# A change to a kernel

A Trainium2 kernel in raw Bass. Each change is traced through the code before it is run; then its result is given, and at the end why.

## The inputs

The reference program's inputs, by name, type and shape:

~~~text
x: float32 [8, 512, 256]
itok_B_0_7: int32 [8]
condB_tauraws: float32 [8]
cond_256: float32 [8, 64]
condB_bn2: float32 [8]
cond_1024: float32 [8, 256]
L0_cond_weight: float32 [8, 256, 256]
L0_cond_bias: float32 [8, 256]
L0_attn_Wq: float32 [256, 256]
L0_attn_Wk: float32 [256, 256]
L0_attn_Wv: float32 [256, 256]
L0_attn_Wo: float32 [256, 256]
L0_attn_G1: float32 [256, 16]
L0_attn_G2: float32 [16, 256]
L0_attn_gamma: float32 [256]
L0_attn_beta: float32 [256]
L0_attn_theta: float32 [16, 1, 16]
L0_cond2_tau_ctx: float32 []
L0_cond2_Wg: float32 [256, 512]
L0_cond2_bg: float32 [256]
L0_cond2_Wn1: float32 [64, 256]
L0_cond2_bn1: float32 [64]
L0_cond2_Wsoma: float32 [256, 256]
L0_cond2_bsoma: float32 [256]
L0_cond2_Wtemp: float32 [256, 256]
L0_cond2_btemp: float32 [256]
L0_cond2_Wout: float32 [256, 256]
L0_cond2_gamma: float32 [256]
L0_cond2_beta: float32 [256]
L0_ffn_w_gate: float32 [1024, 256]
L0_ffn_w_up: float32 [1024, 256]
L0_ffn_w_down: float32 [256, 1024]
~~~

## The kernel

This version passes the check below. Parts that the changes do not touch are left out, as marked.

~~~python
import concourse.bass as bass
from concourse import mybir
from contextlib import ExitStack
import numpy as np
NB, NT, CH = 8, 512, 256
NJ = 4
P = 128
# ... lines 8 to 15 stand in the diff
BP = {}
_off = 0
for _n, _w in (("theta", 256), ("tau", 9), ("ga", 256), ("ba", 256), ("gc", 256), ("bc", 256), ("blend", 2048)):
    BP[_n] = (_off, _off + _w)
    _off += _w
BPN = _off
CP = {}
_off = 0
for _n, _w in (("ident", 128), ("mask", 128), ("diff", 128), ("smask", 256), ("ncol", 4), ("tail", 1), ("pexp", 512)):
    CP[_n] = (_off, _off + _w)
    _off += _w
CPN = _off
class Tok:
    def __init__(self, sem, value, at=0.0):
        self.sem, self.value, self.at = sem, value, at
class Queue:
    def __init__(self, sem, strict, lag):
        self.sem, self.strict, self.lag = sem, strict, lag
        self.rate = 2.1 if lag == 0.2 else 1.0
        self.count, self.items, self.seen, self.clock = 0, [], {}, 0.0
    def wait(self, *toks):
        for t in toks:
# ... lines 38 to 40 left out
            if self.seen.get(t.sem, 0) < t.value:
                self.seen[t.sem] = t.value
                self.items.append(lambda e, t=t: e.wait_ge(t.sem, t.value))
    def op(self, waits, *fns):
        if self.strict and self.count:
            self.wait(Tok(self.sem, self.count))
        self.wait(*waits)
        for f, cost in fns:
            self.clock += cost * self.rate
        for f, cost in fns[:-1]:
            self.items.append(f)
        self.count += 1
        last = fns[-1][0]
        self.items.append(lambda e: last(e).then_inc(self.sem, 1))
        return Tok(self.sem, self.count, self.clock + self.lag)
    def dma(self, waits, sem, value, fn):
        self.wait(*waits)
        self.items.append(lambda e: fn(e).then_inc(sem, 16))
        return Tok(sem, value, self.clock + 3.0)
class Bank:
    def __init__(self, ap):
        self.ap, self.free = ap, []
class Ring:
    def __init__(self, banks):
        self.banks = banks
    def take(self):
        b = min((b for b in self.banks if b.free is not None), key=lambda b: max([t.at for t in b.free], default=0.0))
        w, b.free = b.free, None
        return b, w
def build(nc, x, xT, condW, ids, wpack, wqkv, bpack, cpack, ffnw, out):
# ... lines 71 to 74 left out
    ctx = ExitStack()
    with ctx:
        def sb(name, shape, dt=f32):
            return ctx.enter_context(nc.sbuf_tensor(name, shape, dt))
        def sem(name):
            return ctx.enter_context(nc.semaphore(name))
        W = sb("W", [P, WPN])
        B = sb("B", [P, BPN])
        C = sb("C", [P, CPN])
        PX = C[0:32, CP["pexp"][0]:CP["pexp"][1]].rearrange("p (j t) -> p j t", j=4)
        IDS = sb("IDS", [1, NB], i32)
        WQ = sb("WQ", [P, 2, 1024])
        CS = sb("CS", [P, NJ, 512])
        L = sb("L", [P, 8, P])
        UBL = sb("UBL", [32, CH])
        END = sb("END", [P, 8])
        LA = sb("LA", [P, 16])
        ALC = sb("ALC", [P, 1])
        ONES = sb("ONES", [P, P])
        EPS = sb("EPS", [P, 2])
        HB = sb("HB", [P, 6])
        FW = sb("FW", [P, 3, 2048], bf16)
        WS = sb("WS", [P, 8])
# ... lines 98 to 101 left out
        TH = sb("TH", [P, 2, 512])
# ... lines 103 to 105 left out
        QP = sb("QP", [P, 2, 512])
        KP = sb("KP", [P, 2, 512])
# ... lines 108 to 117 left out
        X1 = sb("X1", [P, 3, NJ, CH])
        X1T = sb("X1T", [P, 2, 2, NT])
        CT = sb("CT", [P, 2, NT])
        WGT = sb("WGT", [P, 2, NT])
        GT = WGT
        H1 = sb("H1", [65, NT])
        MT = sb("MT", [P, 32])
        MOD = sb("MOD", [P, 2, NJ, 8])
        AP_ = sb("AP_", [P, NJ, 32])
        G = sb("G", [P, 2, NJ, CH])
        UB = sb("UB", [32, 2, CH])
        GD = sb("GD", [P, 2, 4, CH])
        SC1 = GD[:, 0, :, :].rearrange("p a b -> p (a b)")
        TT = sb("TT", [P, 2, NT])
# ... lines 132 to 141 stand in the diff
        ZQ = sb("ZQ", [P, 4, CH], bf16)
        FT = sb("FT", [P, 2, 4])
        FH = sb("FH", [P, 1024])
# ... lines 145 to 158 stand in the diff
        T = {}
        def got(*k):
            return T.get(k)
        def w_(n):
            return W[:, WP[n][0]:WP[n][1]]
        def b_(n):
            return B[:, BP[n][0]:BP[n][1]]
        def c_(n):
            return C[:, CP[n][0]:CP[n][1]]
        def size(a):
            n = 1
            for v in a.shape[1:]:
                n *= v
            return n
        def mm(o, l, r, start=True, stop=True):
            return (lambda e: e.matmul(o, l, r, start=start, stop=stop, skip_group_check=True),
# ... lines 175 to 180 stand in the diff
            return fn, 0.08 + size(o) * 1.05e-3
        def tt(o, a, b, op):
            return el(o, lambda e: e.tensor_tensor(o, a, b, op))
        def ts(o, a, s1, op0, s2=None, op1=None):
            if op1 is None:
                return el(o, lambda e: e.tensor_scalar(o, a, s1, None, op0))
            return el(o, lambda e: e.tensor_scalar(o, a, s1, s2, op0, op1))
        def stt(o, a, s, b, op0, op1):
            return el(o, lambda e: e.scalar_tensor_tensor(o, a, s, b, op0, op1))
        def cp(o, a):
            return el(o, lambda e: e.tensor_copy(o, a))
        def rec(o, a):
            return el(o, lambda e: e.reciprocal(o, a))
        def red_(o, a, op, absolute=False):
            return el(a, lambda e: e.tensor_reduce(o, a, AX, op, apply_absolute_value=absolute))
        def ms(o, v):
            return el(o, lambda e: e.memset(o, v))
        def bst(o, a):
            return el(a, lambda e: e.bn_stats(o, a))
        def bag(o, a):
            return el(o, lambda e: e.bn_aggr(o, a))
        ident, mask = c_("ident"), c_("mask")
        t_i = sp.dma([], s_i, 16, lambda e: e.dma_start(IDS[:, :], ids))
        t_c = act.dma([], s_c, 16, lambda e: e.dma_start(C[:, :], cpack))
        t_b = act.dma([], s_b, 16, lambda e: e.dma_start(B[:, 0:BP["blend"][0]], bpack[0:BP["blend"][0]].partition_broadcast(P)))
        def load(b):
            v = 16 * (b + 1)
            def cw(e):
                r = e.value_load(IDS[0:1, b:b + 1], min_val=0, max_val=NB - 1)
                return e.dma_start(CW[:, :], condW[bass.ds(r, 1), :, :].rearrange("a p n -> (a p) n"))
            T["cw", b] = sp.dma([t_i, got("y", b - 1)], s_cw, v, cw)
            T["xt", b] = sp.dma([got("y", b - 1)], s_xt, v, lambda e: e.dma_start(XT[:, :, :], xT[b]))
        def load_x(b, j):
# ... lines 214 to 307 stand in the diff
        NC = NB * NJ
        def N(*keys):
            return [k for k in keys if all(not isinstance(v, int) or v >= 0 for v in k[1:2])]
        def G_(*keys):
            return [T[k] for k in N(*keys)]
        def vheads(s):
            v = V[:, s, :]
            return bass.AP(v.tensor, v.offset, [list(v.ap[0]), [64, 8], [48, 2], [1, 16]])
        def vgroup(s, g):
            v = V[:, s, 128 * g:128 * g + 1]
            return bass.AP(v.tensor, v.offset, [list(v.ap[0]), [64, 2], [48, 2], [1, 16]])
        def stream_a():
            for b in range(NB):
                for o in range(2):
                    yield [("cw", b), ("xt", b)] + N(("proj", 4 * b - 1))
                    bk, fr = ring.take()
# ... lines 324 to 331 left out
                for j in range(NJ):
# ... lines 333 to 335 left out
                    yield [("y", b)] + N(("rk", c - 2), ("rq", c - 2), ("og", c - 3), ("o", c - 2))
                    b1, f1 = ring.take()
                    b2, f2 = ring.take()
                    tp = pe.op([ty, t_wq, t_wg] + f1 + f2,
                               *[mm(bk.ap[:, :], YT[:, h, cols], WQ[:, h, n * 512:(n + 1) * 512], h == 0, h == 1)
                                 for n, bk in ((0, b1), (1, b2)) for h in range(2)])
                    T["proj", c] = tp
                    t1 = act.op([tp] + G_(("rk", c - 2), ("rq", c - 2)), af(TH[:, s, :], b1.ap[:, :], ACT.Tanh, scale=0.5))
                    T["tg", c] = act.op(G_(("og", c - 3)), af(TG[:, s3, :], b2.ap[:, 256:512], ACT.Tanh, scale=0.5))
                    T["v", c] = act.op([t_v0] + G_(("o", c - 2)), af(vheads(s), b2.ap[:, 0:256].rearrange("p (a w e) -> p a w e", a=8, w=2), ACT.Copy))
# ... lines 346 to 359 stand in the diff
                        t = pe.op([T[rr, c], t_c] + fr, *[tr(bk.ap[:, g * P:(g + 1) * P], src[:, s, g * P:(g + 1) * P]) for g in range(4)])
                        T[nm + "T", c] = act.op([t] + G_(("e", c - 2), ("o", c - 2)), af(dst[:, s, :], bk.ap[:, :], ACT.Copy))
                        bk.free = [T[nm + "T", c]]
        def stream_b():
            for c in range(NC):
                j, s, s3 = c % 4, c % 2, c % 3
                yield [("qT", c), ("kT", c), ("v", c)] + N(("o", c - 1))
                eb = [ring.take() for _ in range(4)]
                te = pe.op([T["qT", c], T["kT", c]] + [w for _, fr in eb for w in fr],
                           *[mm(eb[i][0].ap[:, g * P:(g + 1) * P], KT[32 * i:32 * i + 32, s, g * P:(g + 1) * P],
                                QT[32 * i:32 * i + 32, s, g * P:(g + 1) * P]) for g in range(4) for i in range(4)])
                T["e", c] = te
                if j < NJ - 1:
                    t = pe.op([T["rk", c], T["v", c]] + G_(("ss", c - 1)),
# ... lines 374 to 387 left out
                bk, fr = ring.take()
                fns = []
# ... lines 390 to 404 left out
        def stream_c():
            wo = w_("wo").rearrange("p (k n) -> p k n", k=2)
            for c in range(NC):
# ... lines 408 to 412 left out
                bk, fr = ring.take()
# ... lines 414 to 421 left out
                T["on", c] = t = dve.op([T["rs", c]], ts(ON[:, s, :], OG[:, s, :], MV[:, s, 0:1], ALU.subtract, RS[:, s, 1:2], ALU.mult))
                t = pool.op([t, t_b], tt(ON[:, s, :], ON[:, s, :], b_("ga"), ALU.mult))
                T["x1", c] = t = pool.op([t, T["xb", c]] + G_(("st", c - 12)), tt(X1[:, b % 3, j, :], ON[:, s, :], X[:, j, :], ALU.add))
                if b + 1 < NB:
                    load_x(b + 1, j)
                yield [("x1", c)] + N(("gt", b - 2, 1), ("soma", b - 2, 1))
                bk, fr = ring.take()
                t = pe.op([t] + fr, *[tr(bk.ap[:, g * P:(g + 1) * P], X1[:, b % 3, j, g * P:(g + 1) * P]) for g in range(2)])
                T["x1t", c] = act.op([t] + G_(("gt", b - 2, 1), ("soma", b - 2, 1)),
                                     af(X1T[:, b % 2, :, cols], bk.ap[:, 0:256].rearrange("p (k n) -> p k n", k=2), ACT.Copy))
                bk.free = [T["x1t", c]]
        def stream_d():
            wn1 = w_("wn1").rearrange("p (k n) -> p k n", k=2)
            wg = w_("wg").rearrange("p (k n) -> p k n", k=4)
# ... lines 436 to 449 stand in the diff
                T["mod", b] = t = pe.op([T["h1", b]] + fr, *[mm(bk.ap[:, j * 8:(j + 1) * 8], H1[0:65, j * P:(j + 1) * P], w_("wn2")[0:65, :]) for j in range(4)])
                t = act.op([t] + G_(("modv", b - 1)), af(MT[:, :], bk.ap[:, 0:32], ACT.Tanh, scale=0.5))
                bk.free = [t]
# ... lines 453 to 459 stand in the diff
                    T["wg", b, o] = t = pe.op([tx, T["ctx", b]] + fr,
                                              *[mm(bk.ap[:, :], wg[:, h, o * P:(o + 1) * P],
                                                   X1T[:, k, h, :] if h < 2 else CT[:, h - 2, :], h == 0, h == 3) for h in range(4)])
                    t = act.op([t, t_half] + G_(("gtr", 4 * (b - 1) + 3)), af(WGT[:, o, :], bk.ap[:, :], ACT.Tanh, bias=HB[:, o:o + 1], scale=0.5))
                    bk.free = [t]
                    T["gt", b, o] = dve.op([t], stt(GT[:, o, :], WGT[:, o, :], 1.0, X1T[:, k, o, :], ALU.add, ALU.mult))
                for o in range(2):
                    yield N(("sg", b - 1, 1))
                    bk, fr = ring.take()
                    T["soma", b, o] = t = pe.op([tx] + fr, *[mm(bk.ap[:, :], wsoma[:, h, o * P:(o + 1) * P], X1T[:, k, h, :], h == 0, h == 1) for h in range(2)])
                    T["sm", b, o] = act.op([t] + G_(("sg", b - 1, 1)), af(SM[:, o, :], bk.ap[:, :], ACT.Gelu, bias=w_("bsoma")[:, o:o + 1]))
                    bk.free = [T["sm", b, o]]
                for j in range(NJ):
                    yield [("gt", b, 1)] + N(("gd", 4 * (b - 2) + j), ("u", b - 2))
                    bk, fr = ring.take()
# ... lines 475 to 485 stand in the diff
                b, j = c // 4, c % 4
                k = b % 2
# ... lines 488 to 498 stand in the diff
                    fns = []
                    for o in range(2):
                        oc = slice(o * P, (o + 1) * P)
                        for d in range(4):
# ... lines 503 to 509 stand in the diff
                bk.free = [T["tt", c]]
        def stream_f():
            wtemp = w_("wtemp").rearrange("p (k n) -> p k n", k=2)
            wout = w_("wout").rearrange("p (k n) -> p k n", k=2)
            for b in range(NB):
                for o in range(2):
                    yield [("tt", 4 * b + 3), ("sm", b, o)] + N(("wout", 4 * (b - 1) + 3))
                    bk, fr = ring.take()
                    T["temp", b, o] = t = pe.op([T["tt", 4 * b + 3]] + fr, *[mm(bk.ap[:, :], wtemp[:, h, o * P:(o + 1) * P], TT[:, h, :], h == 0, h == 1) for h in range(2)])
                    t = act.op([t, t_half] + G_(("wout", 4 * (b - 1) + 3)), af(TP[:, o, :], bk.ap[:, :], ACT.Tanh, bias=HB[:, 4 + o:5 + o], scale=0.5))
                    bk.free = [t]
# ... lines 521 to 555 stand in the diff
            for c in range(NC):
# ... lines 557 to 563 stand in the diff
                    b1, f1 = ring.take()
                    b2, f2 = ring.take()
                    t = pe.op([T["zq", c], T["fw", 0], T["fw", 1]] + f1 + f2,
                              *[mm(bk.ap[:, :], ZQ[:, c % 4, h * P:(h + 1) * P], w[:, h, nc_], h == 0, h == 1)
                                for bk, w in ((b1, wgt), (b2, wup)) for h in range(2)])
                    T["gu", c] = t
                    t = act.op([t, tf0] + G_(("hp", c - 1, n)), af(FH[:, nc_], b1.ap[:, :], ACT.Tanh, scale=FT[:, s, 0:1]))
                    t = dve.op([t], stt(FS[:, nc_], FH[:, nc_], 1.0, b1.ap[:, :], ALU.add, ALU.mult))
                    b1.free = [t]
                    T["hp", c, n] = t = dve.op([t, T["fw", 2]] + G_(("hm", c - 2)), tt(HP[:, s, nc_], FS[:, nc_], b2.ap[:, :], ALU.mult))
                    b2.free = [t]
                yield [("hp", c, 1)] + N(("htr", c - 1))
                t = dve.op([t], red_(FT[:, s, 1:2], HP[:, s, :], ALU.max, True))
                t = dve.op([t, tf], ts(FT[:, s, 1:2], FT[:, s, 1:2], AM[:, a, 3:4], ALU.mult, 1e-5, ALU.max))
# ... lines 578 to 584 stand in the diff
                b, j, s = c // 4, c % 4, c % 2
# ... lines 586 to 593 stand in the diff
                T["dn", c] = t = pe.op([T["hq", c], T["fw", 2]] + fr, *[mm(bk.ap[:, 0:256], HQ[:, s, i * P:(i + 1) * P], wdn[:, i, :], i == 0, i == 7) for i in range(8)])
                T["fin", c] = t = dve.op([t, T["fq", c]] + [T["x1t", c]], stt(X1[:, b % 3, j, :], bk.ap[:, 0:256], FT[:, s, 3:4], X1[:, b % 3, j, :], ALU.mult, ALU.add))
                bk.free = [t]
# ... lines 597 to 603 stand in the diff
            best = None
            for n, g in enumerate(streams):
                if g[1] is not None and any(k not in T for k in g[1]):
                    continue
                ready = max([T[k].at for k in g[1] or []], default=0.0)
                start = max(ready, pe.clock)
                cost = (start, n)
                if best is None or cost < best[0]:
                    best = (cost, g)
            assert best is not None, [g[1] for g in streams]
# ... lines 614 to 618 left out
        sp.wait(*[T["st", c] for c in range(20, 32)])
        act.wait(Tok(s_u, 64))
# ... lines 621 to 638 left out
        def _(e):
            for f in pe.items:
                f(e)
def _cols(a, k):
    a = np.asarray(a)
    return np.ascontiguousarray(a.reshape(k, P, -1).transpose(1, 0, 2).reshape(P, -1))
def _pad(a):
    a = np.asarray(a)
# ... lines 647 to 652 stand in the diff
    for r in range(32):
        for J in range(NJ):
            pe[r, J] = np.maximum(128 * (J - r // 8 - 1) + np.arange(P) + 1, 0)
    parts = {
        "ident": np.eye(P), "mask": (f >= p) * 1.0, "diff": np.maximum(f - p, 0),
        "smask": (p // 32 == (np.arange(256)[None, :] % 64) // 16) * 1.0,
        "ncol": p + 128 * np.arange(4)[None, :], "tail": 127 - p, "pexp": pe.reshape(P, 512),
    }
    return np.concatenate([np.asarray(parts[n], np.float32) for n in CP], axis=1)
def kernel(**inputs):
    import concourse.bacc as _bacc
    from concourse import mybir as _mybir
    from concourse.bass_utils import run_bass_kernel_spmd as _run
    a = {n: np.asarray(v) for n, v in inputs.items()}
    x = a["x"]
# ... lines 668 to 674 stand in the diff
        "bg": _cols(a["L0_cond2_bg"][:, None], 2), "bsoma": _cols(a["L0_cond2_bsoma"][:, None], 2),
        "btemp": _cols(a["L0_cond2_btemp"][:, None], 2), "bn1": _pad(a["L0_cond2_bn1"][:, None]),
        "taurow": _pad(np.tile(a["condB_tauraws"], 4)[:, None]),
    }
    bp = {"theta": a["L0_attn_theta"], "tau": np.concatenate([a["condB_tauraws"], a["L0_cond2_tau_ctx"].reshape(1)]),
          "ga": a["L0_attn_gamma"], "ba": a["L0_attn_beta"], "gc": a["L0_cond2_gamma"], "bc": a["L0_cond2_beta"],
          "blend": a["cond_1024"]}
    arrays = {
        "x": x.reshape(8, 4, P, 256).transpose(0, 2, 1, 3),
        "xT": x.transpose(0, 2, 1).reshape(8, 2, P, 512).transpose(0, 2, 1, 3),
        "condW": np.concatenate([cwt, cwb], axis=2),
        "ids": a["itok_B_0_7"].reshape(1, 8),
        "wpack": np.concatenate([wp[n] for n in WP], axis=1),
        "wqkv": np.concatenate([a["L0_attn_Wq"], a["L0_attn_Wk"], a["L0_attn_Wv"]], axis=1).reshape(2, P, 768).transpose(1, 0, 2),
# ... lines 689 to 699 left out
~~~

## The check

Each version is built for the chip and then run in the instruction-level simulator with its race detector on. The run must end, and the outputs must be finite and agree with the reference within bounds. A version can fail by a data race, a semaphore race, a deadlock, NaN or inf, wrong values, a read of memory that it has not written, or a refusal by the build. The simulator fills memory that was never written with NaN and refuses most reads of bytes that still belong to an earlier tile.

## Change 1, to the kernel above

~~~diff
--- before.py
+++ after.py
@@ -8,8 +8,8 @@
 MAGIC = 12582912.0
 WP = {}
 _off = 0
-for _n, _w in (("wo", 512), ("wg", 1024), ("wn1", 128), ("wsoma", 512), ("wtemp", 512), ("wout", 512),
-               ("g1", 256), ("g2", 256), ("wn2", 8), ("bg", 2), ("bsoma", 2), ("btemp", 2), ("bn1", 1), ("taurow", 1)):
+for _n, _w in (("g1", 256), ("g2", 256), ("wo", 512), ("wg", 1024), ("wn1", 256), ("wsoma", 512), ("wtemp", 512),
+               ("wout", 512), ("wn2", 8), ("bg", 2), ("bsoma", 2), ("btemp", 2), ("bn1", 1), ("taurow", 1)):
     WP[_n] = (_off, _off + _w)
     _off += _w
 WPN = _off
@@ -132,10 +132,10 @@
         SM = sb("SM", [P, 2, NT])
         TP = sb("TP", [P, 2, NT])
         SG = TP
-        BN2 = sb("BN2", [P, 2, 6])
-        MV2 = sb("MV2", [P, 2, 2])
-        RS2 = sb("RS2", [P, 2, 2])
-        ZN = sb("ZN", [P, 2, CH])
+        BN2 = sb("BN2", [P, 4, 6])
+        MV2 = sb("MV2", [P, 4, 2])
+        RS2 = sb("RS2", [P, 4, 2])
+        ZN = sb("ZN", [P, 4, CH])
         ZG = ZN
         ZM = ZN
         AM = sb("AM", [P, 8, 4])
@@ -145,14 +145,15 @@
         FS = FH
         HP = sb("HP", [P, 2, 1024])
         STG = HP[:, :, :].rearrange("p a b -> p (a b)")
-        HM = sb("HM", [P, 1024])
+        HM = sb("HM", [P, 1024], bf16)
+        IDB = sb("IDB", [P, P], bf16)
         HQ = sb("HQ", [P, 2, 1024], bf16)
         banks = [ctx.enter_context(nc.psum_tensor(f"ps{i}", [P, 512], f32)) for i in range(8)]
         ring = Ring([Bank(b) for b in banks[:6]])
         TB = Bank(banks[6])
         SB = Bank(banks[7])
         pe, act, dve, pool, sp = (Queue(sem("s_" + n), n in ("act", "dve", "pool"), lag) for n, lag in (("pe", 0.25), ("act", 0.25), ("dve", 0.15), ("pool", 0.2), ("sp", 0)))
-        s_w, s_b, s_c, s_i, s_f, s_u, s_q, s_b2 = (sem("d" + n) for n in "wbcifuqB")
+        s_w, s_b, s_c, s_i, s_f, s_u, s_q, s_b2, s_g = (sem("d" + n) for n in "wbcifuqBg")
         s_x = [sem(f"dx{i}") for i in range(NJ)]
         s_xt, s_cw = sem("dxt"), sem("dcw")
         s_o = [sem(f"do{i}") for i in range(12)]
@@ -175,6 +176,10 @@
                     size(r) * 0.42e-3 if r.dtype == bf16 else max(size(r) * 0.84e-3, size(l) * 1.1e-3))
         def tr(o, i):
             return lambda e: e.transpose(o, i, c_("ident")), 0.11
+        def trb(o, i):
+            return lambda e: e.transpose(o, i, IDB[:, :]), 0.06
+        def half(bk):
+            return bk.ap[:, :].bitcast(bf16)
         def af(o, i, f, bias=0.0, scale=1.0):
             return lambda e: e.activation(o, i, f, bias=bias, scale=scale), 0.1 + size(o) * 0.84e-3
         def el(o, fn):
@@ -214,94 +219,105 @@
             T["x", b, j] = sp.dma([got("x1", 4 * (b - 1) + j)], s_x[j], 16 * (b + 1),
                                   lambda e: e.dma_start(X[:, j, :], x[b, :, j, :]))
         load(0)
+        t_g = sp.dma([], s_g, 16, lambda e: e.dma_start(W[:, 0:512], wpack[:, 0:512]))
         t_wq = sp.dma([], s_q, 16, lambda e: e.dma_start(WQ[:, :, 0:768], wqkv))
-        t_w = sp.dma([], s_w, 16, lambda e: e.dma_start(W[:, :], wpack))
+        t_w = sp.dma([], s_w, 16, lambda e: e.dma_start(W[:, 512:], wpack[:, 512:]))
         for j in range(NJ):
             load_x(0, j)
         t_b2 = sp.dma([], s_b2, 16, lambda e: e.dma_start(B[:, BP["blend"][0]:], bpack[BP["blend"][0]:].partition_broadcast(P)))
+        t_idb = dve.op([t_c], cp(IDB[:, :], c_("ident")))
         t_one = dve.op([], ms(ONES[:, :], 1.0))
         t_ap0 = dve.op([], ms(AP_[:, :, :], 0.0))
         t_v0 = dve.op([], ms(V[:, :, :], 0.0))
         t_h1 = dve.op([], ms(H1[64:65, :], 1.0))
         dve.op([], ms(EPS[:, 0:1], 4e-5))
         t_eps = dve.op([], ms(EPS[:, 1:2], -0.5))
+        bk, fr = ring.take()
+        g1, g2 = w_("g1")[0:16, :], w_("g2")[0:16, :]
+        t1 = pe.op([t_g] + fr, *[mm(bk.ap[:, k * 256:(k + 1) * 256], g1[:, k * P:(k + 1) * P], g2) for k in range(2)])
+        t_wg = act.op([t1], af(WQ[:, :, 768:1024], bk.ap[:, :].rearrange("p (k n) -> p k n", k=2), ACT.Copy))
+        bk.free = [t_wg]
         TWO_PI = 6.283185307179586
-        c1 = 6.28125
-        c2 = 0.0019350051879882812
+        c1, c2 = 6.28125, 0.0019350051879882812
         c3 = TWO_PI - c1 - c2
-        ang = STG[:, 0:1024]
-        red = STG[:, 1024:2048]
-        t = None
-        for j in range(NJ):
-            t = dve.op([t_b, t_c], ts(ang[:, j * 256:(j + 1) * 256], b_("theta"), c_("ncol")[:, j:j + 1], ALU.mult))
-        t_cs = None
-        for cs, off in ((0, 0.25), (1, 0.0)):
-            t = dve.op([t, t_cs], ts(SC1[:, :], ang, 1.0 / TWO_PI, ALU.mult, off, ALU.add))
-            t = dve.op([t], ts(SC1[:, :], SC1[:, :], MAGIC, ALU.add, MAGIC, ALU.subtract))
-            t = dve.op([t], stt(red, SC1[:, :], -c1, ang, ALU.mult, ALU.add))
-            t = dve.op([t], stt(red, SC1[:, :], -c2, red, ALU.mult, ALU.add))
-            t = dve.op([t], stt(red, SC1[:, :], -c3, red, ALU.mult, ALU.add))
-            t = dve.op([t], ts(red, red, off * TWO_PI, ALU.add, 3.1415925, ALU.min))
-            t = dve.op([t], ts(red, red, -3.1415925, ALU.max))
-            dst = CS[:, :, :].rearrange("p j (h c d) -> p j h c d", h=16, c=2)[:, :, :, cs, :]
-            t_cs = act.op([t], af(dst, red.rearrange("p (j h d) -> p j h d", j=4, h=16), ACT.Sin))
-        t_cs = dve.op([t_cs], ts(CS[:, :, :], CS[:, :, :], 0.5, ALU.mult))
-        dve.op([], ms(LA[:, :], 0.0))
-        t0 = dve.op([t_b], cp(LA[:, 0:9], b_("tau")))
-        t0 = dve.op([t_w, t0], cp(LA[:, 9:10], w_("taurow")))
-        SP1 = SC1[:, 0:16]
-        SP2 = SC1[:, 16:32]
-        t1 = dve.op([t0, t_cs], stt(SP1, LA[:, :], -1.0, LA[:, :], ALU.mult, ALU.max))
-        t1 = act.op([t1], af(SP2, SP1, ACT.Exp, scale=-1.0))
-        t1 = act.op([t1], af(SP1, SP2, ACT.Ln, bias=1.0))
-        t1 = dve.op([t1], stt(LA[:, :], LA[:, :], 0.0, SP1, ALU.max, ALU.add))
-        t_la = dve.op([t1], ts(LA[:, :], LA[:, :], -1.0, ALU.mult))
-        t_alc = act.op([t_la], af(ALC[:, :], LA[:, 8:9], ACT.Exp))
-        for d in range(8):
-            t1 = act.op([t_la, t_c], af(L[:, d, :], c_("diff"), ACT.Exp, scale=LA[:, d:d + 1]))
-        t_L = dve.op([t1], tt(L[:, :, :], L[:, :, :], mask.unsqueeze(1).to_broadcast([P, 8, P]), ALU.mult))
-        t_end = act.op([t_la], af(END[:, :], LA[:, 0:8], ACT.Exp, scale=c_("tail")))
-        t_px = act.op([t_la], af(PX[:, :, :], c_("pexp")[0:32, :].rearrange("p (j t) -> p j t", j=4), ACT.Exp,
-                                 scale=LA[0:32, 9:10]))
+        def rotation(j0, j1):
+            n = (j1 - j0) * 256
+            ang, red, rnd = STG[:, 0:n], STG[:, 1024:1024 + n], SC1[:, 0:n]
+            t = None
+            for j in range(j0, j1):
+                t = dve.op([t_b, t_c, T.get(("cs", 0))], ts(ang[:, (j - j0) * 256:(j - j0 + 1) * 256], b_("theta"), c_("ncol")[:, j:j + 1], ALU.mult))
+            t_s = T.get(("cs", 0))
+            for cs, off in ((0, 0.25), (1, 0.0)):
+                t = dve.op([t, t_s], ts(rnd, ang, 1.0 / TWO_PI, ALU.mult, off, ALU.add))
+                t = dve.op([t], ts(rnd, rnd, MAGIC, ALU.add, MAGIC, ALU.subtract))
+                t = dve.op([t], stt(red, rnd, -c1, ang, ALU.mult, ALU.add))
+                t = dve.op([t], stt(red, rnd, -c2, red, ALU.mult, ALU.add))
+                t = dve.op([t], stt(red, rnd, -c3, red, ALU.mult, ALU.add))
+                t = dve.op([t], ts(red, red, off * TWO_PI, ALU.add, 3.1415925, ALU.min))
+                t = dve.op([t], ts(red, red, -3.1415925, ALU.max))
+                dst = CS[:, j0:j1, :].rearrange("p j (h c d) -> p j h c d", h=16, c=2)[:, :, :, cs, :]
+                t_s = act.op([t], af(dst, red.rearrange("p (j h d) -> p j h d", j=j1 - j0, h=16), ACT.Sin))
+            t = dve.op([t_s], ts(CS[:, j0:j1, :], CS[:, j0:j1, :], 0.5, ALU.mult))
+            for j in range(j0, j1):
+                T["cs", j] = t
+        rotation(0, 1)
+        t_half = dve.op([t_w], ts(HB[:, :], W[:, WP["bg"][0]:WP["bg"][0] + 6], 0.5, ALU.mult))
         bl = b_("blend").rearrange("p (d c) -> p d c", d=8)
         blc = b_("blend").rearrange("p (d c) -> p c d", d=8)
-        mx = STG[:, 0:256]
-        t1 = dve.op([t_b2, t_cs], red_(mx, blc, ALU.max))
-        t1 = dve.op([t1], tt(bl, bl, mx.unsqueeze(1).to_broadcast([P, 8, CH]), ALU.subtract))
-        t1 = act.op([t1], af(bl, bl, ACT.Exp))
-        t1 = dve.op([t1], red_(mx, blc, ALU.add))
-        t1 = dve.op([t1], rec(mx, mx))
-        t_bl = dve.op([t1], tt(bl, bl, mx.unsqueeze(1).to_broadcast([P, 8, CH]), ALU.mult))
-        t_ubl = None
-        for j in range(NJ):
-            t_ubl = act.dma([t_bl], s_u, 64,
-                            lambda e, j=j: e.dma_start(UBL[8 * j:8 * j + 8, :], B[0:1, BP["blend"][0]:BP["blend"][1]]
-                                                       .rearrange("p (d c) -> p d c", d=8)))
-        bk, fr = ring.take()
-        g1, g2 = w_("g1")[0:16, :], w_("g2")[0:16, :]
-        t1 = pe.op([t_w] + fr, *[mm(bk.ap[:, k * 256:(k + 1) * 256], g1[:, k * P:(k + 1) * P], g2) for k in range(2)])
-        t_wg = dve.op([t1], cp(WQ[:, :, 768:1024], bk.ap[:, :].rearrange("p (k n) -> p k n", k=2)))
-        bk.free = [t_wg]
-        t_half = dve.op([t_w], ts(HB[:, :], W[:, WP["bg"][0]:WP["bg"][0] + 6], 0.5, ALU.mult))
+        def stream_tables():
+            yield [("sqk", 0)]
+            rotation(1, 4)
+            yield [("rq", 0)]
+            t0 = dve.op([], ms(LA[:, :], 0.0))
+            t0 = dve.op([t_b], cp(LA[:, 0:9], b_("tau")))
+            t0 = dve.op([t_w, t0], cp(LA[:, 9:10], w_("taurow")))
+            p1, p2 = SC1[:, 0:16], SC1[:, 16:32]
+            t1 = dve.op([t0, T["cs", 3]], stt(p1, LA[:, :], -1.0, LA[:, :], ALU.mult, ALU.max))
+            t1 = act.op([t1], af(p2, p1, ACT.Exp, scale=-1.0))
+            t1 = act.op([t1], af(p1, p2, ACT.Ln, bias=1.0))
+            t1 = dve.op([t1], stt(LA[:, :], LA[:, :], 0.0, p1, ALU.max, ALU.add))
+            t_la = dve.op([t1], ts(LA[:, :], LA[:, :], -1.0, ALU.mult))
+            mx = STG[:, 0:256]
+            t2 = dve.op([t_b2, T["cs", 3]], red_(mx, blc, ALU.max))
+            t2 = dve.op([t2], tt(bl, bl, mx.unsqueeze(1).to_broadcast([P, 8, CH]), ALU.subtract))
+            T["alc"] = act.op([t_la], af(ALC[:, :], LA[:, 8:9], ACT.Exp))
+            for d in range(8):
+                t1 = act.op([t_la, t_c], af(L[:, d, :], c_("diff"), ACT.Exp, scale=LA[:, d:d + 1]))
+            T["end"] = act.op([t_la], af(END[:, :], LA[:, 0:8], ACT.Exp, scale=c_("tail")))
+            T["px"] = act.op([t_la], af(PX[:, :, :], c_("pexp")[0:32, :].rearrange("p (j t) -> p j t", j=4), ACT.Exp,
+                                        scale=LA[0:32, 9:10]))
+            t2 = act.op([t2], af(bl, bl, ACT.Exp))
+            T["L"] = dve.op([t1], tt(L[:, :, :], L[:, :, :], mask.unsqueeze(1).to_broadcast([P, 8, P]), ALU.mult))
+            yield [("em", 1)]
+            t2 = dve.op([t2], red_(mx, blc, ALU.add))
+            t2 = dve.op([t2], rec(mx, mx))
+            yield [("em", 2)]
+            T["bl"] = dve.op([t2], tt(bl, bl, mx.unsqueeze(1).to_broadcast([P, 8, CH]), ALU.mult))
+            T["ubl"] = None
+            for j in range(NJ):
+                T["ubl"] = act.dma([T["bl"]], s_u, 64,
+                                   lambda e, j=j: e.dma_start(UBL[8 * j:8 * j + 8, :], B[0:1, BP["blend"][0]:BP["blend"][1]]
+                                                              .rearrange("p (d c) -> p d c", d=8)))
         def ffn_weights():
             s = STG
-            tq = [None] * 3
             for n in range(3):
-                first = [t_bl, t_cs] if n == 0 else [tq[n - 1]]
-                yield [] if n == 0 else [('fw', n - 1)]
-                td = sp.dma(first, s_f, 16 * (n + 1), lambda e, n=n, s=s: e.dma_start(s[:, :], ffnw[n]))
-                t = dve.op([td], red_(WS[:, n:n + 1], s[:, :], ALU.add, True))
-                T["wsum", n] = t
+                yield ["bl"] if n == 0 else [("fw", n - 1)]
+                td = sp.dma([T["bl"] if n == 0 else T["fw", n - 1]], s_f, 16 * (n + 1), lambda e, n=n: e.dma_start(s[:, :], ffnw[n]))
+                T["wld", n] = td
+                yield [("wld", n)]
+                T["wsum", n] = dve.op([td], red_(WS[:, n:n + 1], s[:, :], ALU.add, True))
                 yield [("wsum", n)]
                 bk, fr = ring.take()
-                t = pe.op([t, t_one] + fr, mm(bk.ap[:, 0:1], ONES[:, :], WS[:, n:n + 1]))
-                t = dve.op([t], ts(WS[:, n:n + 1], bk.ap[:, 0:1], 1.0 / 262144, ALU.mult, 1e-5, ALU.max))
+                t = pe.op([T["wsum", n], t_one] + fr, mm(bk.ap[:, 0:1], ONES[:, :], WS[:, n:n + 1]))
+                T["ws", n] = t = dve.op([t], ts(WS[:, n:n + 1], bk.ap[:, 0:1], 1.0 / 262144, ALU.mult, 1e-5, ALU.max))
                 bk.free = [t]
-                T["ws", n] = t
                 t = dve.op([t], rec(WS[:, 3 + n:4 + n], WS[:, n:n + 1]))
-                t = dve.op([t], ts(s[:, :], s[:, :], WS[:, 3 + n:4 + n], ALU.mult, MAGIC, ALU.add))
-                t = dve.op([t], ts(s[:, :], s[:, :], MAGIC + 1, ALU.min, MAGIC - 1, ALU.max))
-                tq[n] = T["fw", n] = dve.op([t], ts(FW[:, n, :], s[:, :], MAGIC, ALU.subtract))
+                T["wq1", n] = t = dve.op([t], ts(s[:, :], s[:, :], WS[:, 3 + n:4 + n], ALU.mult, MAGIC, ALU.add))
+                yield [("wq1", n)]
+                T["wq2", n] = t = dve.op([t], ts(s[:, :], s[:, :], MAGIC + 1, ALU.min, MAGIC - 1, ALU.max))
+                yield [("wq2", n)]
+                T["fw", n] = dve.op([t], ts(FW[:, n, :], s[:, :], MAGIC, ALU.subtract))
+            yield [("fw", 2)]
             t = dve.op([T["ws", 0], T["ws", 1]], stt(WS[:, 6:7], WS[:, 0:1], 0.5, WS[:, 1:2], ALU.mult, ALU.mult))
             T["ws", 3] = dve.op([T["ws", 0]], ts(WS[:, 7:8], WS[:, 0:1], 0.5, ALU.mult))
             T["ws", 4] = t
@@ -346,14 +362,14 @@
                     b2.free = [T["v", c]]
                     T["sqk", c] = tq = dve.op([t1], stt(SQK[:, s, :], TH[:, s, :], 1.0, b1.ap[:, :], ALU.add, ALU.mult))
                     b1.free = [tq]
-                    yield [("sqk", c)] + N(("qT", c - 2), ("smm", c - 2), ("kT", c - 2))
+                    yield [("sqk", c), ("cs", j)] + N(("qT", c - 2), ("smm", c - 2), ("kT", c - 2))
                     def rope(eng, dst, col, waits):
                         v = SQK[:, s, col:col + 256].rearrange("p (h d) -> p h d", h=16)
                         return eng.op(waits, tt(dst[:, s, :].rearrange("p (h c d) -> p h c d", h=16, c=2),
                                                 v.unsqueeze(2).to_broadcast([P, 16, 2, 16]),
                                                 CS[:, j, :].rearrange("p (h c d) -> p h c d", h=16, c=2), ALU.mult))
-                    T["rk", c] = rope(pool, KP, 256, [tq, t_cs] + G_(("kT", c - 2), ("smm", c - 2)))
-                    T["rq", c] = rope(dve, QP, 0, [tq, t_cs] + G_(("qT", c - 2)))
+                    T["rk", c] = rope(pool, KP, 256, [tq, T["cs", j]] + G_(("kT", c - 2), ("smm", c - 2)))
+                    T["rq", c] = rope(dve, QP, 0, [tq, T["cs", j]] + G_(("qT", c - 2)))
                     for nm, src, dst, rr in (("q", QP, QT, "rq"), ("k", KP, KT, "rk")):
                         yield [(rr, c)] + N(("e", c - 2), ("o", c - 2))
                         bk, fr = ring.take()
@@ -436,14 +452,14 @@
             wsoma = w_("wsoma").rearrange("p (k n) -> p k n", k=2)
             for b in range(NB):
                 k = b % 2
-                yield [("x1t", 4 * b + 3)] + N(("wg", b - 1, 1), ("mod", b - 1))
+                yield [("x1t", 4 * b + 3), "alc", "end"] + N(("wg", b - 1, 1), ("mod", b - 1))
                 tx = T["x1t", 4 * b + 3]
                 bk, fr = ring.take()
-                t = pe.op([tx, t_w] + fr, *[mm(bk.ap[0:64, :], wn1[:, h, :], X1T[:, k, h, :], h == 0, h == 1) for h in range(2)])
+                t = pe.op([tx, t_w] + fr, *[mm(bk.ap[:, :], wn1[:, h, :], X1T[:, k, h, :], h == 0, h == 1) for h in range(2)])
                 T["h1", b] = act.op([t, t_h1] + G_(("mod", b - 1)), af(H1[0:64, :], bk.ap[0:64, :], ACT.Gelu, bias=w_("bn1")[0:64, :]))
                 bk.free = [T["h1", b]]
                 for h in range(2):
-                    T["ctx", b] = dve.op([tx, t_alc] + G_(("wg", b - 1, 1)), el(CT[:, h, :], lambda e, h=h, k=k: e.tensor_tensor_scan(
+                    T["ctx", b] = dve.op([tx, T["alc"]] + G_(("wg", b - 1, 1)), el(CT[:, h, :], lambda e, h=h, k=k: e.tensor_tensor_scan(
                         CT[:, h, :], ALC[:, 0:1].to_broadcast([P, NT]), X1T[:, k, h, :], 0.0, ALU.mult, ALU.add)))
                 yield [("h1", b)] + N(("modv", b - 1), ("gd", 4 * (b - 2) + 3), ("u", b - 1))
                 bk, fr = ring.take()
@@ -453,7 +469,7 @@
                 T["modv", b] = tmod = dve.op([t] + G_(("gd", 4 * (b - 2) + 3), ("apd", b - 1)),
                                              ts(MOD[:, k, :, :], MT[:, :].rearrange("p (j d) -> p j d", j=4), 0.25, ALU.mult, 0.5, ALU.add))
                 for j in range(NJ):
-                    T["apd", b] = dve.op([tmod, t_end, t_ap0] + G_(("u", b - 1)), tt(AP_[:, j, 8 * j:8 * j + 8], MOD[:, k, j, :], END[:, :], ALU.mult))
+                    T["apd", b] = dve.op([tmod, T["end"], t_ap0] + G_(("u", b - 1)), tt(AP_[:, j, 8 * j:8 * j + 8], MOD[:, k, j, :], END[:, :], ALU.mult))
                 for o in range(2):
                     yield [("ctx", b)] + N(("gtr", 4 * (b - 1) + 3))
                     bk, fr = ring.take()
@@ -475,11 +491,11 @@
                     T["gtr", 4 * b + j] = t = pe.op([T["gt", b, 1]] + fr, *[tr(bk.ap[:, o * P:(o + 1) * P], GT[:, o, j * P:(j + 1) * P]) for o in range(2)])
                     T["g", 4 * b + j] = act.op([t] + G_(("gd", 4 * (b - 2) + j), ("u", b - 2)), af(G[:, k, j, :], bk.ap[:, 0:256], ACT.Copy))
                     bk.free = [T["g", 4 * b + j]]
-                yield [("g", 4 * b + 3), ("apd", b)] + N(("tmp", 4 * (b - 2) + 3))
+                yield [("g", 4 * b + 3), ("apd", b), "ubl"] + N(("tmp", 4 * (b - 2) + 3))
                 bk, fr = ring.take()
                 T["u", b] = t = pe.op([T["apd", b]] + [T["g", 4 * b + j] for j in range(4)] + fr,
                                       *[mm(bk.ap[0:32, 0:256], AP_[:, j, :], G[:, k, j, :], j == 0, j == 3) for j in range(4)])
-                T["ub", b] = dve.op([t, t_ubl] + G_(("tmp", 4 * (b - 2) + 3)), tt(UB[:, k, :], bk.ap[0:32, 0:256], UBL[:, :], ALU.mult))
+                T["ub", b] = dve.op([t, T["ubl"]] + G_(("tmp", 4 * (b - 2) + 3)), tt(UB[:, k, :], bk.ap[0:32, 0:256], UBL[:, :], ALU.mult))
                 bk.free = [T["ub", b]]
         def stream_e():
             for c in range(NC):
@@ -488,11 +504,11 @@
                 bk = TB
                 for q in range(2):
                     if q == 0:
-                        yield [("g", c), ("modv", b)] + N(("tmpq", c - 1, q))
+                        yield [("g", c), ("modv", b), "bl"] + N(("tmpq", c - 1, q))
                     else:
                         yield N(("tmpq", c - 1, q), ("temp", b - 1, 1))
                     for d in range(4):
-                        t = dve.op([T["g", c], T["modv", b], t_bl, t_la] + G_(("tmpq", c - 1, q)),
+                        t = dve.op([T["g", c], T["modv", b], T["bl"]] + G_(("tmpq", c - 1, q)),
                                    stt(GD[:, q, d, :], bl[:, 4 * q + d, :], MOD[:, k, j, 4 * q + d:4 * q + d + 1], G[:, k, j, :], ALU.mult, ALU.mult))
                     T["gd", c] = T["gdq", c, q] = t
                     yield [("gdq", c, q)] + ([("ub", b)] if q else [])
@@ -503,7 +519,7 @@
                             fns.append(mm(bk.ap[:, oc], GD[:, q, d, oc], L[:, 4 * q + d, :], q == 0 and o == 0 and d == 0, False))
                         if j and q:
                             fns.append(mm(bk.ap[:, oc], UB[0:8 * j, k, oc], PX[0:8 * j, j, :], False, False))
-                    T["tmpq", c, q] = pe.op([T["gd", c], t_L, t_px] + ([T["ub", b]] if q else bk.free), *fns)
+                    T["tmpq", c, q] = pe.op([T["gd", c], T["L"], T["px"]] + ([T["ub", b]] if q else bk.free), *fns)
                 T["tmp", c] = T["tmpq", c, 1]
                 T["tt", c] = act.op([T["tmp", c]] + G_(("temp", b - 1, 1)),
                                     af(TT[:, :, j * P:(j + 1) * P], bk.ap[:, 0:256].rearrange("p (k n) -> p k n", k=2), ACT.Copy))
@@ -521,35 +537,35 @@
                     T["sg", b, o] = dve.op([t, T["sm", b, o]], stt(SG[:, o, :], TP[:, o, :], 1.0, SM[:, o, :], ALU.add, ALU.mult))
                 for j in range(NJ):
                     c = 4 * b + j
-                    s = c % 2
-                    yield [("sg", b, 1)] + N(("zn", c - 2), ("ztr", c - 2), ("fin", c - 8))
+                    s = c % 4
+                    yield [("sg", b, 1)] + N(("ztr", c - 4))
                     bk, fr = ring.take()
                     T["wout", c] = t = pe.op([T["sg", b, 1]] + fr, *[mm(bk.ap[:, 0:256], SG[:, h, j * P:(j + 1) * P], wout[:, h, :], h == 0, h == 1) for h in range(2)])
+                    T["zc", c] = act.op([t] + G_(("ztr", c - 4)), af(ZN[:, s, :], bk.ap[:, 0:256], ACT.Copy))
                     t = dve.op([t], bst(BN2[:, s, :], bk.ap[:, 0:256]))
-                    t = dve.op([t] + G_(("zn", c - 2)), bag(MV2[:, s, :], BN2[:, s, :]))
-                    t = pool.op([t, t_eps] + G_(("zn", c - 2)), ts(RS2[:, s, 0:1], MV2[:, s, 1:2], EPS[:, 0:1], ALU.add))
-                    t = pool.op([t], tt(RS2[:, s, 1:2], RS2[:, s, 0:1], EPS[:, 1:2], ALU.pow))
-                    T["rs2", c] = t
-                    yield [("rs2", c)]
-                    T["zn", c] = t = dve.op([t] + G_(("ztr", c - 2)), ts(ZN[:, s, :], bk.ap[:, 0:256], MV2[:, s, 0:1], ALU.subtract, RS2[:, s, 1:2], ALU.mult))
-                    bk.free = [t]
-                    t = pool.op([t], tt(ZG[:, s, :], ZN[:, s, :], b_("gc"), ALU.mult))
-                    T["zg", c] = pool.op([t], tt(ZG[:, s, :], ZG[:, s, :], b_("bc"), ALU.add))
-                    if j > 0:
-                        yield from stream_g(c - 1)
-                yield from stream_g(4 * b + 3)
-        def stream_g(c):
-            s, a = c % 2, c % 8
-            yield [("zg", c)] + N(("fin", c - 8), ("gu", c - 4))
-            t = dve.op([T["zg", c]] + G_(("fin", c - 8)), red_(AM[:, a, 0:1], ZG[:, s, :], ALU.max, True))
-            t = dve.op([t], ts(AM[:, a, 1:2], AM[:, a, 0:1], 1e-5, ALU.max, 1.0 / 127, ALU.mult))
-            t = dve.op([t], rec(AM[:, a, 2:3], AM[:, a, 1:2]))
-            T["zm", c] = t = dve.op([t], ts(ZM[:, s, :], ZG[:, s, :], AM[:, a, 2:3], ALU.mult, MAGIC, ALU.add))
-            yield [("zm", c)]
-            bk, fr = ring.take()
-            T["ztr", c] = t = pe.op([t] + fr, *[tr(bk.ap[:, g * P:(g + 1) * P], ZM[:, s, g * P:(g + 1) * P]) for g in range(2)])
-            T["zq", c] = act.op([t] + G_(("gu", c - 4)), af(ZQ[:, c % 4, :], bk.ap[:, 0:256], ACT.Copy, bias=-MAGIC))
-            bk.free = [T["zq", c]]
+                    bk.free = [T["zc", c], t]
+                    t = dve.op([t] + G_(("zn", c - 4)), bag(MV2[:, s, :], BN2[:, s, :]))
+                    t = pool.op([t, t_eps] + G_(("zn", c - 4)), ts(RS2[:, s, 0:1], MV2[:, s, 1:2], EPS[:, 0:1], ALU.add))
+                    T["rs2", c] = pool.op([t], tt(RS2[:, s, 1:2], RS2[:, s, 0:1], EPS[:, 1:2], ALU.pow))
+        def stream_g():
+            for c in range(NC):
+                s, a = c % 4, c % 8
+                yield [("rs2", c), ("zc", c)] + N(("fin", c - 8))
+                T["zn", c] = t = dve.op([T["zc", c], T["rs2", c]], ts(ZN[:, s, :], ZN[:, s, :], MV2[:, s, 0:1], ALU.subtract, RS2[:, s, 1:2], ALU.mult))
+                t = dve.op([t], tt(ZG[:, s, :], ZN[:, s, :], b_("gc"), ALU.mult))
+                t = dve.op([t], tt(ZG[:, s, :], ZG[:, s, :], b_("bc"), ALU.add))
+                t = dve.op([t] + G_(("fin", c - 8)), red_(AM[:, a, 0:1], ZG[:, s, :], ALU.max, True))
+                t = dve.op([t], ts(AM[:, a, 1:2], AM[:, a, 0:1], 1e-5, ALU.max, 1.0 / 127, ALU.mult))
+                t = dve.op([t], rec(AM[:, a, 2:3], AM[:, a, 1:2]))
+                T["zm", c] = t = dve.op([t], ts(ZM[:, s, :], ZG[:, s, :], AM[:, a, 2:3], ALU.mult, MAGIC, ALU.add))
+        def stream_g2():
+            for c in range(NC):
+                s = c % 4
+                yield [("zm", c)] + N(("gu", c - 4))
+                bk, fr = ring.take()
+                T["ztr", c] = t = pe.op([T["zm", c]] + fr, *[tr(bk.ap[:, g * P:(g + 1) * P], ZM[:, s, g * P:(g + 1) * P]) for g in range(2)])
+                T["zq", c] = act.op([t] + G_(("gu", c - 4)), af(ZQ[:, c % 4, :], bk.ap[:, 0:256], ACT.Copy, bias=-MAGIC))
+                bk.free = [T["zq", c]]
         def stream_h():
             wgt = FW[:, 0, :].rearrange("p (k n) -> p k n", k=2)
             wup = FW[:, 1, :].rearrange("p (k n) -> p k n", k=2)
@@ -557,7 +573,7 @@
                 s, a = c % 2, c % 8
                 for n in range(2):
                     nc_ = slice(n * 512, (n + 1) * 512)
-                    yield [("zq", c), ("ws", 3)] + N(("fin", c - 2), ("hm", c - 2), ("hp", c - 1, n))
+                    yield [("zq", c), ("ws", 3), ("fw", 2)] + N(("fin", c - 2), ("hm", c - 2), ("hp", c - 1, n))
                     if n == 0:
                         tf0 = dve.op([T["zm", c], T["ws", 3]] + G_(("fin", c - 2)), tt(FT[:, s, 0:1], AM[:, a, 1:2], WS[:, 7:8], ALU.mult))
                         tf = dve.op([], stt(AM[:, a, 3:4], AM[:, a, 1:2], AM[:, a, 1:2], WS[:, 6:7], ALU.mult, ALU.mult))
@@ -578,7 +594,8 @@
                 t = dve.op([t], rec(FT[:, s, 2:3], FT[:, s, 1:2]))
                 t = dve.op([t], ts(FT[:, s, 2:3], FT[:, s, 2:3], AM[:, a, 3:4], ALU.mult, 127.0, ALU.mult))
                 T["fq", c] = dve.op([T["ws", 2], t], ts(FT[:, s, 3:4], FT[:, s, 1:2], WS[:, 2:3], ALU.mult, 1.0 / 127, ALU.mult))
-                T["hm", c] = pool.op([t] + G_(("htr", c - 1)), ts(HM[:, :], HP[:, s, :], FT[:, s, 2:3], ALU.mult, MAGIC, ALU.add))
+                t = pool.op([t], ts(HP[:, s, :], HP[:, s, :], FT[:, s, 2:3], ALU.mult, MAGIC, ALU.add))
+                T["hm", c] = pool.op([t] + G_(("htr", c - 1)), ts(HM[:, :], HP[:, s, :], -MAGIC, ALU.add, 1.0, ALU.mult))
         def stream_i():
             wdn = FW[:, 2, :].rearrange("p (k n) -> p k n", k=8)
             for c in range(NC):
@@ -586,8 +603,8 @@
                 yield [("hm", c)] + N(("dn", c - 2))
                 for n in range(2):
                     bk, fr = ring.take()
-                    T["htr", c] = t2 = pe.op([T["hm", c]] + fr, *[tr(bk.ap[:, g * P:(g + 1) * P], HM[:, n * 512 + g * P:n * 512 + (g + 1) * P]) for g in range(4)])
-                    T["hq", c] = th = act.op([t2] + G_(("dn", c - 2)), af(HQ[:, s, n * 512:(n + 1) * 512], bk.ap[:, :], ACT.Copy, bias=-MAGIC))
+                    T["htr", c] = t2 = pe.op([T["hm", c]] + fr, *[trb(half(bk)[:, g * P:(g + 1) * P], HM[:, n * 512 + g * P:n * 512 + (g + 1) * P]) for g in range(4)])
+                    T["hq", c] = th = act.op([t2] + G_(("dn", c - 2)), af(HQ[:, s, n * 512:(n + 1) * 512], half(bk)[:, 0:512], ACT.Copy))
                     bk.free = [th]
                 yield [("hq", c)]
                 bk, fr = ring.take()
@@ -597,7 +614,7 @@
                 T["st", c] = sp.dma([t], s_o[c % 12], 16 * (c // 12 + 1), lambda e, b=b, j=j: e.dma_start(out[b, j], X1[:, b % 3, j, :]))
         def stream_w():
             yield from ffn_weights()
-        streams = [[g(), None] for g in (stream_i, stream_h, stream_f, stream_e, stream_d, stream_c, stream_b, stream_a, stream_w)]
+        streams = [[g(), None] for g in (stream_i, stream_h, stream_g2, stream_g, stream_f, stream_e, stream_d, stream_c, stream_b, stream_a, stream_w, stream_tables)]
         for g in streams:
             g[1] = next(g[0])
         while streams:
@@ -647,6 +664,10 @@
     o = np.zeros((P, a.shape[1]), a.dtype)
     o[:a.shape[0]] = a
     return o
+def _wide(a):
+    o = np.zeros((a.shape[0], P), a.dtype)
+    o[:, :a.shape[1]] = a
+    return o
 def _constants():
     p, f = np.arange(P)[:, None], np.arange(P)[None, :]
     pe = np.zeros((P, NJ, P), np.float32)
@@ -668,7 +689,7 @@
     cwt = a["L0_cond_weight"].transpose(0, 2, 1).reshape(8, 2, P, 256).transpose(0, 2, 1, 3).reshape(8, P, 512)
     cwb = a["L0_cond_bias"].reshape(8, 2, P).transpose(0, 2, 1)
     wp = {
-        "wo": _cols(a["L0_attn_Wo"], 2), "wg": _cols(a["L0_cond2_Wg"].T, 4), "wn1": _cols(a["L0_cond2_Wn1"].T, 2),
+        "wo": _cols(a["L0_attn_Wo"], 2), "wg": _cols(a["L0_cond2_Wg"].T, 4), "wn1": _cols(_wide(a["L0_cond2_Wn1"].T), 2),
         "wsoma": _cols(a["L0_cond2_Wsoma"].T, 2), "wtemp": _cols(a["L0_cond2_Wtemp"].T, 2),
         "wout": _cols(a["L0_cond2_Wout"].T, 2), "g1": _pad(a["L0_attn_G1"].T), "g2": _pad(a["L0_attn_G2"]),
         "wn2": _pad(np.concatenate([a["cond_256"].T, a["condB_bn2"][None, :]], axis=0)),
~~~

### Trace

1. Hunks in order.
- `WP` is reordered: `g1`, `g2` first, `wn1` 256 wide.
- `BN2`, `MV2`, `RS2`, `ZN` get four slots.
- `HM` becomes bf16. `IDB` and semaphore `s_g` are new.
- `trb` and `half` are added.
- The W load is split into columns 0:512 and 512 onward. WG is computed early and copied out by `act`.
- `rotation(0, 1)` stays in the setup. The remaining tables move to `stream_tables`, with tokens in `T`.
- `ffn_weights` gains yields.
- Rope waits on `("cs", j)`. Stream d waits on `"alc"`, `"end"`, `"ubl"`; stream e on `"bl"`.
- Stream f copies the output bank to ZN. Normalisation moves to `stream_g`, transposes to `stream_g2`.
- Pool quantises in two steps; stream i transposes bf16.
- The host pads `wn1` through `_wide`.

2. W layout. `g1` is 0:256 and `g2` is 256:512, exactly the part loaded under `s_g`. The first PE operation waits `t_g`. The host concatenates `for n in WP`, so the order follows. `_wide` turns [256, 64] into [256, 128], and `_cols(..., 2)` gives [128, 256], matching 256. The matmul then has 128 weight columns and `bk.ap[:, :]` has 128 partitions. H1 reads rows 0:64 only. Shapes agree.

3. PE used to wait `t_w` at its first operation and now waits only `t_g`. Could `wo` be read before W lands? The wo matmul lines are left out. But `t_half = dve.op([t_w], ...)` precedes every stream operation on DVE, and DVE is strict. `sqk` for chunk 0 comes after it, its result feeds the transposes and attention, and `wo` consumes that. The order is transitive through semaphores. `IDB` is the same: nothing waits on `t_idb`, but `hm` depends on later DVE operations, each of which waited for its predecessor.

4. WG. `t_wg = act.op([t1], af(WQ[:, :, 768:1024], ...))` writes columns disjoint from the `s_q` DMA's 0:768. Projection waits `t_wq, t_wg`. The bank is freed by `t_wg`.

5. Rotation. For (0,1) n is 256; for (1,4) n is 768: ang 0:768, red 1024:1792, rnd 0:768 of 1024. The second cs pass overwrites red only after `dve.op([t, t_s], ...)`, so the first Sin read has ended. The destination for (1,4) is [P,3,16,16], and red splits into the same shape. The scaling waits for the second Sin; its token covers the first because `act` is strict. Chunks read `CS[:, j, :]` after `T["cs", j]`. For chunk 0 the token exists from setup; for chunks 1 to 3 the stream yields on it; for chunk 31 j=3 exists. No chunk reads a half-made table.

6. Who shares STG (which is HP) and SC1 (which is GD slot 0) with the delayed tables? `ffn_weights` first yields `["bl"]`, and its DMA waits `T["bl"]`, the last reader of `mx`. HP's regular writer yields `("fw", 2)` and waits on it. GD's writer waits `T["bl"]`, issued on strict DVE after `t_la`, which had waited the ACT Ln. Both aliases are closed, across the new yields too.

7. Lost waits `t_la`, `t_L`, `t_px`, `t_alc`, `t_end`, `t_ubl`. Stream e uses `T["L"], T["px"]` after yielding on `"bl"`, which is set later in the same generator. Stream d yields on `"alc", "end"` before using them. `T["ubl"]` is None only inside a step without a yield, and `"ubl"` is yielded before use. Four UBL DMAs all count to 64 on `s_u`, and only 64 is waited.

8. Can the builder's scheduler run dry? Tables need `("sqk", 0)`, then `("rq", 0)`, which needs only cs 0. Then come `em` 1 and 2, whose chunks need cs 1 and 2, set by then. The line that sets `em` is left out. Stream w needs `bl`, stream h needs `fw` 2, and nothing in attention for the first chunks needs h. `wout(c)` needs `ztr(c-4)`, which needs `gu(c-8)`: chunk 8 needs `gu(0)`, already possible. `zn(c)` needs `fin(c-8)`. No printed cycle. Queue items are emitted after the tokens they wait on, so runtime waits follow a topological order.

9. ZN slots, s=c%4. Chunk 0 writes slot 0 with no wait; chunk 4 waits `ztr(0)`, the PE read of the last value; chunk 31 uses slot 3 after `ztr(27)`. ZG and ZM are the same bytes, all DVE until PE reads, and `zm(c)` gates that. MV2 and RS2 writes wait `zn(c-4)`, which exists because `ztr(c-4)` was yielded. DVE overwrites MV2 after `zn`, which had waited for Pool's `rs2`. AM uses c%8 and waits `fin(c-8)`.

10. The output bank of `wout` now has two readers: `T["zc", c] = act.op([t] + ...)` and `t = dve.op([t], bst(...))`. Both wait only on PE, so nothing orders them against each other, in the same bank and all quadrants. The Trainium skill (PSUM) says ScalarE-read with VectorE-read on one bank and quadrant raises `PSUM_COLLISION` on the chip. By bytes it is read against read, so neither changes the data, and PE reuse is safe because `bk.free = [T["zc", c], t]` covers both. Whether the simulator's detector counts two reads as a bank conflict is not shown. This stays open as the chief risk.

11. HM path. Pool writes HP in place as fp32 value plus MAGIC, so rounding happens at that add. Then it adds -MAGIC and writes integers of magnitude at most 127 to bf16, which is exact. HP slot s is rewritten at c+2 after `hm(c)`, now the second Pool operation. HM is one buffer and its write waits `htr(c-1)`; both halves are issued in one step, so the token is the later one. No Pool operand is in PSUM.

12. Transpose: HM bf16, IDB bf16, output `half(bk)` is [P,1024] bf16, four blocks of 128 in 0:512, which is 1 KiB of one bank. The Trainium skill (PSUM) says 2-byte transposes write pairs as a word; unit step, even count and aligned starts put each element at its own address. ACT reads PSUM as bf16, which is legal. Later matmuls in the bank begin with start=True. Whether `bitcast` rescales the last dimension is the builder's matter.

13. Space. W grows 512 bytes, ZN 2048, IDB 256, small tiles about 80; HM shrinks 2048. Net growth is below 1 KiB per partition, and the total cannot be formed with declarations left out.

14. Weighing. Data dependencies, aliases and scheduling close on printed lines. The riskiest new access is ACT's copy of the wout bank beside DVE's `bn_stats`. As memory traffic it is read against read, and `bk.free` with both tokens closes the only write that could follow. The forecast is a pass, with a data race by bank conflict as the main alternative.

Verdict before the run: it passes the check (chance of passing: 66 in 100).

### Result

The version failed with a data race.

~~~text
PsumBankConflict: PSUM bank conflict (core 0): DVE READ(ps0) and the earlier Activation READ(ps0) both use PSUM bank 0, partitions 0-31, and nothing orders them: the earlier instruction is Activation instruction #111 and engine DVE is only synchronized with Activation instructions through #110.
Prior Instruction I-4871 : ACT Activation wait:S[s_pe]>=98 out=[dt.float32@ZN_set:[[1024, 128], [1, 256]]] in=[dt.float32@ps0_set:[[512, 128], [1, 256]], 0, 1, 0] func=ActivationFunctionType.Copy  update:S[s_act]++1
Current Instruction I-1707 : DVE BNStats wait:S[s_pe]>=98 out=[dt.float32@BN2_set:[[24, 128], [1, 6]]] in=[dt.float32@ps0_set:[[512, 128], [1, 256]]]  update:S[s_dve]++1
~~~

## Trying a fix

Step 10 found it: Activation #111 is `T["zc", c]`, the message's earlier read of `ps0`, and the DVE read is `bst`. Both carry only `S[s_pe]>=98`, while DVE knows Activation through #110. The `bst` line must wait for `T["zc", c]`.

~~~diff
--- before.py
+++ after.py
@@ -543,5 +543,5 @@
                     T["wout", c] = t = pe.op([T["sg", b, 1]] + fr, *[mm(bk.ap[:, 0:256], SG[:, h, j * P:(j + 1) * P], wout[:, h, :], h == 0, h == 1) for h in range(2)])
                     T["zc", c] = act.op([t] + G_(("ztr", c - 4)), af(ZN[:, s, :], bk.ap[:, 0:256], ACT.Copy))
-                    t = dve.op([t], bst(BN2[:, s, :], bk.ap[:, 0:256]))
+                    t = dve.op([T["zc", c]], bst(BN2[:, s, :], bk.ap[:, 0:256]))
                     bk.free = [T["zc", c], t]
                     t = dve.op([t] + G_(("zn", c - 4)), bag(MV2[:, s, :], BN2[:, s, :]))
~~~

The copy waits for PE, so `bst` still follows the matmul and now follows the copy too; the bank has one reader at a time. The copy is emitted first and depends only on `ztr(c-4)`, so no cycle arises. No space is added. The printed projection and stream h readers are already chained. A fault hidden later in the run is the remaining risk, chiefly in the bf16 transposes; a pass is likely. Chance of passing: 83 in 100.

The patched version passed the check.

The run confirms that waiting on `T["zc", c]` clears the conflict and exposes no second fault; the patched version was not run on a chip. This is a cure: it gives up the overlap of copy and `bn_stats`, which the bank forbids, and keeps the rest of the change. The forecast's "depends only on `ztr(c-4)`" is false: `act.op([t] + ...)` also waits for the `wout` matmul and earlier Activation work.

## Why change 1 failed

The Trainium skill's PSUM page forbids two engines in one bank and 32-partition quadrant at the same time, reads against reads included. Before the change DVE alone read this bank, in `bst` and in the `ZN` normalisation, so no order between two reading engines was needed. On a chip, by that page, colliding reads mostly return wrong data. One PE count releases both reads, so they can overlap.

The trace in hindsight. Step 10 found the exact pair and quoted the collision rule, then argued that "By bytes it is read against read, so neither changes the data" and left the detector's behaviour open. Neither read changes the bank, but by the page it cited colliding readers mostly get wrong data, so that argument does not make the pair safe. Step 14 repeated the slip: it called `bk.free` enough because it closed "the only write that could follow", although the rule needs no write.

Printed neighbours showed the missing order. In stream a, `sqk` reads `b1` under `[t1]`, the Tanh's token. In stream h, the `stt` that reads `b1` waits for the Tanh that read `b1`. In the printed lines, only the `wout` bank had readers on two engines with no token between them; the patched version adds it.

Step 10's "Both wait only on PE" holds in effect: the copy's additional `("ztr", c - 4)` is also a PE token and does not order the copy against `bst`. The step 13 sum recounts to 848 bytes, as claimed below 1 KiB.

To carry over. When a change adds a second engine's access to a PSUM bank and 32-partition quadrant, check that semaphores order it against the first engine's access, directly or through another engine. A shared producer wait and a free list holding both readers do not order them, and two unordered reads of one bank and quadrant by two engines already conflict.
